# Spreading the expert-routing steps over new slots of the attention loop, with fp16 rank matmuls

A Trainium2 kernel in raw Bass, reviewed for correctness before it was run.

## The reference

~~~python
import numpy as np
import jax
import jax.numpy as jnp
def _softmax(x, axis=-1):
    return jax.nn.softmax(x, axis=axis)
def _gelu(x):
    return jax.nn.gelu(x, approximate=True)
def _silu(x):
    return jax.nn.silu(x)
def _sigmoid(x):
    return jax.nn.sigmoid(x)
def _layernorm(x, axis=-1, eps=1e-05):
    m = jnp.mean(x, axis=axis, keepdims=True)
    v = jnp.var(x, axis=axis, keepdims=True)
    return (x - m) / jnp.sqrt(v + eps)
def _scatter_add(tgt, idx, src, axis=0):
    return tgt.at[idx].add(src)
def _segment_sum(src, seg, n):
    return jax.ops.segment_sum(src, seg, n)
kernel_name = 'mk_flamingo_gated_d1_seqx_r4_fe80a8'
def setup_inputs(seed: int=0):
    np.random.seed(seed)
    _w = jnp.asarray
    def _rec_inputs():
        import jax
        import jax.numpy as jnp
        _rk = jax.random.key(seed)
        x = 0.002226 + 0.9996 * jax.random.normal(jax.random.fold_in(_rk, 1), (32, 112, 256), jnp.float32)
        _lenS = 112 - jax.random.randint(jax.random.fold_in(_rk, 7), (32,), 0, max(1, 112 // 4) + 1, jnp.int32)
        _lenS2 = 375 - jax.random.randint(jax.random.fold_in(_rk, 8), (32,), 0, max(1, 375 // 4) + 1, jnp.int32)
        _ctx_1024P = jax.random.normal(jax.random.fold_in(_rk, 11), (32, 16, 256), jnp.float32)
        _ctx_1024c = jax.random.dirichlet(jax.random.fold_in(_rk, 511), 0.3 * jnp.ones((16,), jnp.float32), (32, 375))
        _ctx_1024t = jnp.einsum('bsk,bkd->bsd', _ctx_1024c, _ctx_1024P)
        _ctx_1024t = _ctx_1024t * jax.lax.rsqrt(jnp.mean(jnp.square(_ctx_1024t)) + 1e-12) * 0.953939
        ctx_1024 = -7.10856e-05 + 0.999911 * (_ctx_1024t + 0.3 * jax.random.normal(jax.random.fold_in(_rk, 611), (32, 375, 256), jnp.float32))
        _validS = jnp.arange(112)[None, :] < _lenS[:, None]
        _validS2 = jnp.arange(375)[None, :] < _lenS2[:, None]
        _causal = jnp.tril(jnp.ones((112, 112), dtype=bool))
        mask_BxS2_bk0 = jnp.logical_not(jnp.broadcast_to(_validS2[:, :], (32, 375)))
        _g = jax.random.normal(jax.random.fold_in(_rk, 9001), (2, 1), jnp.float32)
        _g = jnp.sign(_g) * jnp.maximum(jnp.abs(_g), 1.0) + (_g == 0) * 1.0
        g_xattn = _g[0]
        g_ffn = _g[1]
        return (x, ctx_1024, mask_BxS2_bk0, g_xattn, g_ffn)
    x, ctx_1024, mask_BxS2_bk0, g_xattn, g_ffn = _rec_inputs()
    def _L0_xattn_setup():
        import jax, jax.numpy as jnp
        import numpy as np
        HEADS = 8
        DIM_HEAD = 64
        SCALE = DIM_HEAD ** (-0.5)
        LN_EPS = 1e-05
        NEG_INF = -1e+30
        def layernorm(x, gamma, beta):
            mu = jnp.mean(x, axis=-1, keepdims=True)
            var = jnp.var(x, axis=-1, keepdims=True)
            return (x - mu) * jax.lax.rsqrt(var + LN_EPS) * gamma + beta
        key = jax.random.key(seed)
        ks = jax.random.split(key, 8)
        b, f, n, d, inner = (8, 2048, 64, 256, HEADS * DIM_HEAD)
        x = jax.random.normal(ks[0], (b, f, d), dtype=jnp.float32)
        latents = jax.random.normal(ks[1], (b, n, d), dtype=jnp.float32)
        key_padding_mask = jax.random.randint(ks[2], (b, f), 0, 2) > 0
        s = 0.02
        return {'x': x, 'latents': latents, 'key_padding_mask': key_padding_mask, 'kv_gate': jnp.float32(-4.0), 'gamma_media': jnp.ones((d,), jnp.float32), 'beta_media': jnp.zeros((d,), jnp.float32), 'gamma_lat': jnp.ones((d,), jnp.float32), 'beta_lat': jnp.zeros((d,), jnp.float32), 'Wq': jax.random.normal(ks[3], (d, inner), jnp.float32) * s, 'Wk': jax.random.normal(ks[4], (d, inner), jnp.float32) * s, 'Wv': jax.random.normal(ks[5], (d, inner), jnp.float32) * s, 'Wout': jax.random.normal(ks[6], (inner, d), jnp.float32) * s}
    _L0_xattn_all = _L0_xattn_setup()
    _L0_xattn_in = {k: v for k, v in _L0_xattn_all.items() if k in ('kv_gate', 'gamma_media', 'beta_media', 'gamma_lat', 'beta_lat', 'Wq', 'Wk', 'Wv', 'Wout')}
    del _L0_xattn_all
    def _L0_ffn_setup():
        import jax, jax.numpy as jnp
        import numpy as np
        E, K = (8, 2)
        key = jax.random.key(seed)
        ks = jax.random.split(key, 5)
        B, S, H, I = (2, 256, 256, 1024)
        scale_h = 1.0 / np.sqrt(H)
        scale_i = 1.0 / np.sqrt(I)
        return {'hidden_states': jax.random.normal(ks[0], (B, S, H), jnp.float32), 'conf_w': jax.random.normal(ks[1], (E, H), jnp.float32) * 0.1 * scale_h, 'conf_b': jnp.zeros((E,), jnp.float32), 'gate_w': jax.random.normal(ks[2], (E, I, H), jnp.float32) * scale_h, 'up_w': jax.random.normal(ks[3], (E, I, H), jnp.float32) * scale_h, 'down_w': jax.random.normal(ks[4], (E, H, I), jnp.float32) * scale_i, 'wealth': jnp.ones((E,), jnp.float32)}
    _L0_ffn_all = _L0_ffn_setup()
    _L0_ffn_in = {k: v for k, v in _L0_ffn_all.items() if k in ('conf_w', 'conf_b', 'gate_w', 'up_w', 'down_w', 'wealth')}
    del _L0_ffn_all
    return {'x': x, 'ctx_1024': ctx_1024, 'mask_BxS2_bk0': mask_BxS2_bk0, 'g_xattn': g_xattn, 'g_ffn': g_ffn, 'L0_xattn_kv_gate': _L0_xattn_in['kv_gate'], 'L0_xattn_gamma_media': _L0_xattn_in['gamma_media'], 'L0_xattn_beta_media': _L0_xattn_in['beta_media'], 'L0_xattn_gamma_lat': _L0_xattn_in['gamma_lat'], 'L0_xattn_beta_lat': _L0_xattn_in['beta_lat'], 'L0_xattn_Wq': _L0_xattn_in['Wq'], 'L0_xattn_Wk': _L0_xattn_in['Wk'], 'L0_xattn_Wv': _L0_xattn_in['Wv'], 'L0_xattn_Wout': _L0_xattn_in['Wout'], 'L0_ffn_conf_w': _L0_ffn_in['conf_w'], 'L0_ffn_conf_b': _L0_ffn_in['conf_b'], 'L0_ffn_gate_w': _L0_ffn_in['gate_w'], 'L0_ffn_up_w': _L0_ffn_in['up_w'], 'L0_ffn_down_w': _L0_ffn_in['down_w'], 'L0_ffn_wealth': _L0_ffn_in['wealth']}
def reference(x, ctx_1024, mask_BxS2_bk0, g_xattn, g_ffn, L0_xattn_kv_gate, L0_xattn_gamma_media, L0_xattn_beta_media, L0_xattn_gamma_lat, L0_xattn_beta_lat, L0_xattn_Wq, L0_xattn_Wk, L0_xattn_Wv, L0_xattn_Wout, L0_ffn_conf_w, L0_ffn_conf_b, L0_ffn_gate_w, L0_ffn_up_w, L0_ffn_down_w, L0_ffn_wealth):
    import jax
    import jax.numpy as jnp
    def _L0_xattn_ref(x, latents, key_padding_mask, kv_gate, gamma_media, beta_media, gamma_lat, beta_lat, Wq, Wk, Wv, Wout):
        import jax, jax.numpy as jnp
        import numpy as np
        HEADS = 8
        DIM_HEAD = 64
        SCALE = DIM_HEAD ** (-0.5)
        LN_EPS = 1e-05
        NEG_INF = -1e+30
        def layernorm(x, gamma, beta):
            mu = jnp.mean(x, axis=-1, keepdims=True)
            var = jnp.var(x, axis=-1, keepdims=True)
            return (x - mu) * jax.lax.rsqrt(var + LN_EPS) * gamma + beta
        b, f, d = x.shape
        n = latents.shape[1]
        x = layernorm(x, gamma_media, beta_media)
        latents = layernorm(latents, gamma_lat, beta_lat)
        kv = jnp.concatenate((x, latents * kv_gate), axis=1)
        q = (latents @ Wq).reshape(b, n, HEADS, DIM_HEAD)
        k = (kv @ Wk).reshape(b, f + n, HEADS, DIM_HEAD)
        v = (kv @ Wv).reshape(b, f + n, HEADS, DIM_HEAD)
        sim = jnp.einsum('bqhd,bkhd->bhqk', q * SCALE, k)
        sim = sim - jax.lax.stop_gradient(jnp.max(sim, axis=-1, keepdims=True))
        valid_feat = ~key_padding_mask
        valid_full = jnp.concatenate((valid_feat, jnp.ones((b, n), dtype=bool)), axis=1)
        sim = jnp.where(valid_full[:, None, None, :], sim, NEG_INF)
        attn = jax.nn.softmax(sim, axis=-1)
        out = jnp.einsum('bhqk,bkhd->bqhd', attn, v).reshape(b, n, HEADS * DIM_HEAD)
        return out @ Wout
    def _L0_ffn_ref(hidden_states, conf_w, conf_b, gate_w, up_w, down_w, wealth):
        import jax, jax.numpy as jnp
        import numpy as np
        E, K = (8, 2)
        x = hidden_states
        confidences = jax.nn.sigmoid(jnp.einsum('bsh,eh->bse', x, conf_w) + conf_b)
        bids = confidences * wealth
        top_bids, selected_experts = jax.lax.top_k(bids, K)
        sorted_bids = -jnp.sort(-bids, axis=-1)
        payments = jnp.broadcast_to(sorted_bids[..., K:K + 1], top_bids.shape)
        routing_weights = jax.nn.softmax(top_bids, axis=-1)
        combine = jnp.sum(jax.nn.one_hot(selected_experts, E, dtype=x.dtype) * routing_weights[..., None], axis=2)
        def ffn(gw, uw, dw):
            g = jnp.einsum('bsh,ih->bsi', x, gw)
            u = jnp.einsum('bsh,ih->bsi', x, uw)
            return jnp.einsum('bsi,hi->bsh', jax.nn.silu(g) * u, dw)
        expert_out = jax.vmap(ffn)(gate_w, up_w, down_w)
        output = jnp.einsum('ebsh,bse->bsh', expert_out, combine)
        return output
    x = x + jnp.tanh(g_xattn[0]) * _L0_xattn_ref(ctx_1024, _layernorm(x, axis=-1), mask_BxS2_bk0, L0_xattn_kv_gate, L0_xattn_gamma_media, L0_xattn_beta_media, L0_xattn_gamma_lat, L0_xattn_beta_lat, L0_xattn_Wq, L0_xattn_Wk, L0_xattn_Wv, L0_xattn_Wout)
    x = x + jnp.tanh(g_ffn[0]) * _L0_ffn_ref(_layernorm(x, axis=-1), L0_ffn_conf_w, L0_ffn_conf_b, L0_ffn_gate_w, L0_ffn_up_w, L0_ffn_down_w, L0_ffn_wealth)
    return x
_drawn_inputs = setup_inputs
def setup_inputs(seed=0):
    import zlib
    import numpy as np
    out = dict(_drawn_inputs(seed))
    spreads = {'L0_xattn_gamma_media': (1.0, 0.6),
     'L0_xattn_beta_media': (0.0, 0.8),
     'L0_xattn_gamma_lat': (1.0, 0.6),
     'L0_xattn_beta_lat': (0.0, 0.535),
     'L0_ffn_conf_b': (0.0, 0.1),
     'L0_ffn_wealth': (1.0, 0.2)}
    factors = {'L0_xattn_Wq': 4.792, 'L0_xattn_Wk': 5.414}
    for name, (base, spread) in spreads.items():
        noise = np.random.default_rng([zlib.crc32(name.encode()), seed]).standard_normal(out[name].shape)
        drawn = base * np.exp(spread * noise) if base else spread * noise
        out[name] = jnp.asarray(drawn.astype(out[name].dtype))
    for name, factor in factors.items():
        out[name] = (out[name] * factor).astype(out[name].dtype)
    return out
~~~

## The kernel before

This version passed the check below.

Parts that the change does not touch are left out, as marked.

~~~python
from contextlib import ExitStack
import concourse.bass as bass
from concourse import mybir
F32 = mybir.dt.float32
F32R = mybir.dt.float32r
F16 = mybir.dt.float16
I32 = mybir.dt.int32
U8 = mybir.dt.uint8
ALU = mybir.AluOpType
ACT = mybir.ActivationFunctionType
AX = mybir.AxisListType
P = 128
B, S, D = 32, 112, 256
SC = 375
CJ, CP = 3, 125
KD = D // P
H, DH = 8, 64
INNER = H * DH
MB = INNER // P
NK = SC + S + 1
QC = NK
TC = NK + S
KC = 4
KR = NK // KC
E, I = 8, 1024
IB = I // P
SCALE = DH ** -0.5
EPS = 1e-5
NEG = -1e30
PQ, PZ, PK, PV_, NPIECE = 0, 2, 4, 4 + MB, 4 + MB + KC
PRO = 2 + NPIECE
QB = MB // 2
SLOT_PIECES = {0: [PQ, PQ + 1], 2: [PK, PK + 1], 3: [PK + 2], 4: [PK + 3, PV_], 5: [PV_ + 1], 6: [PV_ + 2], 7: [PV_ + 3]}
SLOTS = 3
LN_MAX = D ** 0.5
TOP = 2.0 ** 14
P_TOP = 2.0 ** 12
TOK = B * S
PAIRS = B // 2
PADT = -(-(2 * S + P - 1) // P)
CAP = TOK + PADT * P - 2 * S
NT = (2 * TOK + E * (P - 1)) // P
XROWS = E * CAP + P
XW = D + 2
WCOL = 3 * KD * I
WG, WU, WD = 0, KD * I, 2 * KD * I
WPB = B // E
WCH = WCOL // WPB
AHEAD = 4
assert AHEAD * P * E <= 2 * (TOK - 4 * S)
WLD, WAHEAD = 8, 2
ORDER = (0, 2, 3, 1, 4, 5, 6, 7)
QUADS = B // 4
RCHAIN = 20
QUAD_AT = {(1, 2): (0, 1), (1, 3): (2, 3), (1, 4): (4,), (1, 5): (5,), (1, 6): (6,), (1, 7): (7,),
           (2, 0): (8,), (2, 1): (9,), (2, 2): (10,), (2, 3): (11,), (2, 4): (12, 13),
           (3, 0): (16,), (3, 1): (17,), (3, 2): (18,), (3, 3): (19,), (3, 4): (20,)}
PAIR_AT = {(B - 1, 4): (0, 1, 2, 3), (B - 1, 5): (4, 5, 6), (B - 1, 6): (7, 8, 9), (B - 1, 7): (10, 11, 12, 13),
           (B, 3): (16, 17), (B, 4): (18, 19, 20),
           (B + 1, 2): (0, 1, 2, 3, 4), (B + 1, 3): (5, 6, 7, 8, 9), (B + 1, 4): (10, 11, 12, 13),
           (B + 1, 6): (16, 17), (B + 1, 7): (18, 19, 20)}
def build(nc, x, ctxt, mask, scal, lnw, wqkv, wout, confw, confbw, wffn, out):
    xs = nc.dram_tensor("routed_rows", (XROWS, XW), F32).ap()
    wsp = nc.dram_tensor("split_experts", (E, P, 2, WCOL), F32).ap()
    ctx = ExitStack()
    with ctx:
        def sem(name):
            return ctx.enter_context(nc.semaphore(name))
        def sb(name, shape, dt, stack=ctx):
            return stack.enter_context(nc.sbuf_tensor(name, shape, dt))
        def psum(name, shape, stack):
            return stack.enter_context(nc.psum_tensor(name, shape, F32))
        ident = sb("ident", [P, P], F32)
# ... lines 74 to 107 left out
        x1 = [sb(f"x1_{i}", [S, D], F32) for i in range(2)]
        filled = sb("filled", [S, E], F32)
        first_pref = sb("first_pref", [S, E], F32)
        tok_id = sb("tok_id", [S, 4], F32)
        zrow = sb("zrow", [S, 4, 2, XW], F32)
        lg = sb("lg", [S, 4, E], F32)
        ex = sb("ex", [S, 4, E], F32)
        bids = sb("bids", [S, 4, E], F32)
        tmp = sb("tmp", [S, 4, E], F32)
        top = sb("top", [S, 2, 4], F32)
        pick = sb("pick", [S, 4], F32)
        oh = sb("oh", [S, 2, 4, E], F32)
        both = sb("both", [S, 4, E], F32)
        gap = sb("gap", [S, 4], F32)
        gexp = sb("gexp", [S, 4], F32)
        w1 = sb("w1", [S, 4], F32)
        slot = sb("slot", [S, 4, E], F32)
        at_slot = sb("at_slot", [S, 2, 4, E], F32)
        slot_c = sb("slot_c", [S, 2, 4], F32)
        slot_i = sb("slot_i", [S, 2, 4], I32)
        pa = ExitStack()
        kT, v, qT = [None, None], [None, None], [None, None]
        kT[0] = sb("kT0", [P, 2, MB, NK], F16, pa)
        v[0] = sb("v0", [KR, 2, KC, INNER], F16, pa)
        qT[0] = sb("qT0", [P, 2, MB, P], F16, pa)
        zTs = [sb(f"zTs{i}", [P, 2, KD, TC], F16, pa) for i in range(2)]
        zT = sb("zT", [P, KD, TC], F32, pa)
        wr = sb("wr", [P, 4, KD * INNER], F32, pa)
        wparts = sb("wparts", [P, 2, WCH], F32R, pa)
        kT[1] = sb("kT1", [P, 2, MB, NK], F16, pa)
        v[1] = sb("v1", [KR, 2, KC, INNER], F16, pa)
        qT[1] = sb("qT1", [P, 2, MB, P], F16, pa)
        ws = sb("ws", [P, 2, 4, KD * INNER], F16, pa)
        lnv = sb("lnv", [P, 4, KD], F32, pa)
        lnkv = sb("lnkv", [P, 2, KD], F32, pa)
        confT = sb("confT", [P, KD, E], F32, pa)
        confb = sb("confb", [S, 2, E], F32, pa)
        ones = sb("ones", [P, P], F32, pa)
        lnsq = sb("lnsq", [P, 6, KD], F32, pa)
        sq = sb("sq", [P, 8], F32, pa)
        bound = sb("bound", [P, 5], F32, pa)
        small = sb("small", [P, 5], F32, pa)
        fit = sb("fit", [P, 5], F32, pa)
        held = sb("held", [P, 3], F32, pa)
        twice = sb("twice", [P, 2], F32, pa)
        undo = sb("undo", [P, 2], F32, pa)
        sim_undo = sb("sim_undo", [P, 1], F32, pa)
        earlier = sb("earlier", [S, S], F32, pa)
        iot = sb("iot", [P, 64], I32, pa)
        iot2 = sb("iot2", [1, 2, E, E], I32, pa)
        xc = [sb(f"xc{i}", [CP, CJ, D], F32, pa) for i in range(2)]
        xl = [sb(f"xl{i}", [S, D], F32, pa) for i in range(2)]
        xres = [sb(f"xres{i}", [S, D], F32, pa) for i in range(2)]
        mraw = [sb(f"mraw{i}", [S, SC], U8, pa) for i in range(2)]
        madd = [sb(f"madd{i}", [S, NK], F32, pa) for i in range(2)]
        bn = sb("bn", [P, 4, 6], F32, pa)
        mv = sb("mv", [P, 4, 2], F32, pa)
        rs = sb("rs", [P, 4], F32, pa)
        rs_t = sb("rs_t", [P, 4], F32, pa)
        shift = sb("shift", [P, 4], F32, pa)
        z = sb("z", [P, 4, D], F32, pa)
# ... lines 169 to 171 left out
        rsum = [sb(f"rsum{i}", [S, H], F32, pa) for i in range(2)]
        pT = [sb(f"pT{i}", [KR, 2, KC, P], F16, pa) for i in range(2)]
        rinv = sb("rinv", [S, H], F32, pa)
        ao = sb("ao", [S, INNER], F32, pa)
        aoT = sb("aoT", [P, 2, MB, S], F16, pa)
        bn1 = sb("bn1", [S, 6], F32, pa)
        mv1 = sb("mv1", [S, 2], F32, pa)
# ... lines 179 to 192 left out
        lg_P = tP[0:S, 480:480 + E]
        rank_P = ptP[1][0:S, :, S:S + E]
        tot_P = ptP[1][0:S, 0, S + E:S + 2 * E]
        pp.close()
        pa.close()
# ... lines 198 to 224 left out
        s_sim, s_max, s_exp, s_pt = sem("s_sim"), sem("s_max"), sem("s_exp"), sem("s_pt")
        s_pthi, s_ptlo, s_pv = sem("s_pthi"), sem("s_ptlo"), sem("s_pv")
        s_rinv, s_ao, s_aot, s_aohi, s_aolo, s_y, s_x1 = [sem(n) for n in (
            "s_rinv", "s_ao", "s_aot", "s_aohi", "s_aolo", "s_y", "s_x1")]
# ... lines 229 to 244 left out
        def apart(eng):
            eng.sem_inc(s_carry, 1)
        def holds(b, lo, hi):
            return lo <= b <= hi if isinstance(b, int) else True
        def seq(b, n):
# ... lines 250 to 256 left out
        def _(sp):
# ... lines 258 to 335 left out
            for n in range(SLOTS, E):
                last = sp.value_load(tile_end_i[0:1, n - SLOTS:n - SLOTS + 1], min_val=0, max_val=NT)
                sp.wait_ge(s_down, last + 1)
                apart(sp)
                load_expert(n)
# ... lines 341 to 343 left out
        def _(pool):
            nc.gpsimd.memset(ident[:, :], 0.0).then_inc(s_ident, 1)
            nc.gpsimd.memset(ones[:, :], 1.0).then_inc(s_ident, 1)
            nc.gpsimd.memset(minus_half[:, :], -0.5)
            for i in range(2):
# ... lines 349 to 404 left out
            def split_weights(b):
                pool.wait_ge(s_wst, 16 * (b + 1) if isinstance(b, int) else b * 16 + 16)
                need(pool, s_wput, b * 16)
                apart(pool)
# ... lines 409 to 506 left out
        def _(act):
# ... lines 508 to 521 left out
            for i in range(4):
                act.wait_ge(s_wld[i], 16)
                last = nc.scalar.activation(wsq[:, i, :], wr[:, i, :], ACT.Square, accum_out=sq[:, i:i + 1])
            last.then_inc(s_squares, 1)
            def weights_hi(i):
                act.wait_ge(s_fit, 1)
                nc.scalar.activation(ws[:, 0, i, :], wr[:, i, :], ACT.Copy, scale=fit[:, i:i + 1]).then_inc(s_wsplit, 1)
            def norm_rows(b, p, part):
                if part == 0:
                    act.wait_ge(s_rstd, b + 1)
                    need(act, s_piece, 0 if isinstance(b, int) and b == 0 else zseq(b - 1, KD - 1) + 1)
                    for i in range(2):
                        nc.scalar.activation(z[0:CP, i, :], xc[p][:, i, :], ACT.Identity, bias=shift[0:CP, i:i + 1], scale=rs[0:CP, i:i + 1])
                else:
                    nc.scalar.activation(z[0:CP, 2, :], xc[p][:, 2, :], ACT.Identity, bias=shift[0:CP, 2:3], scale=rs[0:CP, 2:3])
                    nc.scalar.activation(z[0:S, 3, :], xl[p][:, :], ACT.Identity, bias=shift[0:S, 3:4], scale=rs[0:S, 3:4]).then_inc(s_z, 1)
# ... lines 538 to 548 left out
            def piece_hi(b, p, n):
                act.wait_ge(s_piece, seq(b - 1, n) + 1)
                src = fP[n % 2]
                if n < PZ:
                    o, i = qT[p][:, 0, n * QB:(n + 1) * QB, 0:S], src[:, 0:QB * S].rearrange("p (m s) -> p m s", m=QB)
                elif n < PV_:
                    o, i = kT[p][:, 0, n - PK, :], src[:, 0:NK]
                else:
                    o, i = v[p][:, 0, n - PV_, :], src[0:KR, 0:INNER]
                nc.scalar.activation(o, i, ACT.Copy, scale=1.0 / TOP).then_inc(s_phi, 1)
# ... lines 559 to 564 left out
            def probs_hi(b, h):
                n = b * H + h
                act.wait_ge(s_pt, n + 1)
                need(act, s_pv, n - 1)
                nc.scalar.activation(pT[h % 2][:, 0, :, 0:S], ptP[h % 2][0:KR, :, 0:S], ACT.Copy, scale=P_TOP).then_inc(s_pthi, 1)
            def heads_out_hi(b):
                act.wait_ge(s_aot, b + 1)
# ... lines 572 to 586 left out
            def body(b, g, q):
                p = g % 2
                routing = holds(b, 5, B - 1)
                for h in range(H):
                    if h == 4 and holds(b, 1, B):
# ... lines 592 to 597 left out
                    if holds(b, 0, B - 2):
                        for n in SLOT_PIECES.get(h, []):
                            piece_hi(b + 1, 1 - p, n)
                    if h < 2 and holds(b, 1, B):
                        probs_hi(b - 1, H - 2 + h)
                    if h >= 2 and holds(b, 0, B - 1):
                        probs_hi(b, h - 2)
                    if holds(b, 0, B - 1):
                        exps(b, p, h)
                    if h == 7 and holds(b, 1, B):
                        norm2_out(b - 1)
                    if h in (5, 6) and holds(b, 0, B - 4):
                        norm_rows(b + 3, 1 - p, h - 5)
                    if h == 5 and holds(b, 4, B - 1):
                        copy_rows(b - 4, g, q - 1)
                    if h == 1 and g == 1 and routing:
                        route_exps(slice(0, 4), q * 4)
                    if h == 7 and g == 2 and routing:
                        route_gap(slice(0, 4), q - 1)
                    if isinstance(b, int) and b >= B - 1:
                        if (b, h) == (B - 1, 3):
                            route_exps(slice(0, 2), B - 2)
                        if (b, h) == (B, 1):
                            route_gap(slice(0, 2), QUADS - 1)
                            copy_rows(B - 4, 0, QUADS - 1)
                            copy_rows(B - 3, 1, QUADS - 1)
                        if (b, h) == (B, 5):
                            copy_rows(B - 2, 2, QUADS - 1)
                        if (b, h) == (B + 1, 1):
                            route_exps(slice(2, 4), B)
                            copy_rows(B - 1, 3, QUADS - 1)
                        if (b, h) == (B + 1, 5):
                            route_gap(slice(2, 4), QUADS)
            for part in range(2):
                norm_rows(0, 0, part)
# ... lines 633 to 640 left out
            for n in range(NPIECE):
                if n == PZ:
                    rows_out(1)
                    rows_hi(1, 1)
                elif n != PZ + 1:
                    piece_hi(0, 0, n)
            for part in range(2):
# ... lines 648 to 688 left out
        def _(dve):
# ... lines 690 to 701 left out
            def load_count(b, p, step):
                return (b // 2 + 1) * step if isinstance(b, int) else (b - p) * (step // 2) + step
            def norm_stats(b, p):
                dve.wait_ge(s_xc[p], load_count(b, p, 32))
# ... lines 706 to 721 left out
            def piece_lo(b, p, n):
                dve.wait_ge(s_phi, seq(b - 1, n) + 1)
                src = fP[n % 2]
                if n < PZ:
                    half = slice(n * QB, (n + 1) * QB)
                    o, hi, i = qT[p][:, 1, half, 0:S], qT[p][:, 0, half, 0:S], src[:, 0:QB * S].rearrange("p (m s) -> p m s", m=QB)
                elif n < PV_:
                    o, hi, i = kT[p][:, 1, n - PK, :], kT[p][:, 0, n - PK, :], src[:, 0:NK]
                else:
                    o, hi, i = v[p][:, 1, n - PV_, :], v[p][:, 0, n - PV_, :], src[0:KR, 0:INNER]
                nc.vector.scalar_tensor_tensor(out=o, in0=i, scalar=1.0 / TOP, in1=hi, op0=ALU.mult, op1=ALU.subtract).then_inc(s_plo, 1)
            def masked_max(b, p, h):
                n = b * H + h
# ... lines 735 to 741 left out
            def probs_lo(b, h):
                n = b * H + h
                dve.wait_ge(s_pthi, n + 1)
                nc.vector.scalar_tensor_tensor(out=pT[h % 2][:, 1, :, 0:S], in0=ptP[h % 2][0:KR, :, 0:S], scalar=P_TOP,
                                               in1=pT[h % 2][:, 0, :, 0:S], op0=ALU.mult, op1=ALU.subtract).then_inc(s_ptlo, 1)
# ... lines 747 to 777 left out
                return ap.unsqueeze(1).to_broadcast([S, rows.stop - rows.start, E])
            def per_batch(ap, rows):
                return ap.unsqueeze(2).to_broadcast([S, rows.stop - rows.start, E])
            chain = [0]
            def after_last(n):
                need(dve, s_route, n * RCHAIN + chain[0])
            def link(ins):
                chain[0] += 1
                ins.then_inc(s_route, 1)
            def route(n, rows, step):
                if step < 14:
                    choose(n, rows, step)
                elif step < 18:
                    weigh_choice(n, rows, step)
                else:
                    place(n, rows, step)
            def choose(n, rows, step):
                if step == 0:
                    chain[0] = 0
                    dve.wait_ge(s_rexp, n + 1)
                    link(nc.vector.tensor_scalar(tmp[:, rows, :], ex[:, rows, :], 1.0, None, ALU.add))
                    return
                after_last(n)
                c, m = (0, step - 3) if step < 8 else (1, step - 9)
                if step == 1:
                    link(nc.vector.reciprocal(bids[:, rows, :], tmp[:, rows, :]))
                elif step == 2:
                    link(nc.vector.tensor_tensor(bids[:, rows, :], bids[:, rows, :], per_expert(confb[:, 1, :], rows), ALU.mult))
                elif step == 8:
                    link(nc.vector.scalar_tensor_tensor(out=bids[:, rows, :], in0=oh[:, 0, rows, :], scalar=-3.0e38, in1=bids[:, rows, :],
                                                        op0=ALU.mult, op1=ALU.add))
                elif m == 0:
                    link(nc.vector.tensor_reduce(top[:, c, rows], bids[:, rows, :], AX.X, ALU.max))
                elif m == 1:
                    link(nc.vector.tensor_tensor(tmp[:, rows, :], bids[:, rows, :], per_batch(top[:, c, rows], rows), ALU.is_equal))
                elif m == 2:
                    link(nc.vector.tensor_tensor(tmp[:, rows, :], tmp[:, rows, :], per_expert(first_pref[:, :], rows), ALU.mult))
                elif m == 3:
                    link(nc.vector.tensor_reduce(pick[:, rows], tmp[:, rows, :], AX.X, ALU.max))
                else:
                    link(nc.vector.tensor_tensor(oh[:, c, rows, :], per_expert(first_pref[:, :], rows), per_batch(pick[:, rows], rows), ALU.is_equal))
                if step == 13:
                    after_last(n)
                    nc.vector.tensor_tensor(gap[:, rows], top[:, 1, rows], top[:, 0, rows], ALU.subtract)
                    nc.vector.tensor_tensor(both[:, rows, :], oh[:, 0, rows, :], oh[:, 1, rows, :], ALU.add).then_inc(s_oh, 1)
            def route_rank(n, rows):
                dve.wait_ge(s_rank, n + 1)
                link(nc.vector.tensor_tensor(slot[:, rows, :], rank_P[:, rows, :], per_expert(filled[:, :], rows), ALU.add))
                after_last(n)
                link(nc.vector.tensor_tensor(filled[:, :], filled[:, :], tot_P, ALU.add))
            def weigh_choice(n, rows, step):
                if step == 16:
                    dve.wait_ge(s_gexp, n + 1)
                    link(nc.vector.tensor_scalar(w1[:, rows], gexp[:, rows], 1.0, None, ALU.add))
                else:
                    after_last(n)
                    link(nc.vector.reciprocal(w1[:, rows], w1[:, rows]))
            def place(n, rows, step):
                after_last(n)
                width = rows.stop - rows.start
                if step == 18:
                    for half in range(2):
                        if rows.start <= half * 2 < rows.stop:
                            need(dve, s_scat[half], (QUADS - 1 if rows.stop - rows.start == 2 else n) * 64)
                    nc.vector.tensor_scalar(zrow[:, rows, 0, D + 1:D + 2], w1[:, rows].unsqueeze(2), gates[0:S, 1:2], None, ALU.mult)
                    nc.vector.scalar_tensor_tensor(out=zrow[:, rows, 1, D + 1:D + 2], in0=w1[:, rows].unsqueeze(2), scalar=gates[0:S, 1:2],
                                                   in1=gexp[:, rows].unsqueeze(2), op0=ALU.mult, op1=ALU.mult)
                    nc.vector.tensor_copy(zrow[:, rows, :, D:D + 1].bitcast(I32).rearrange("p g c w -> p g (c w)"),
                                          tok_id[:, rows].unsqueeze(2).to_broadcast([S, width, 2]))
                    link(nc.vector.tensor_tensor(at_slot[:, :, rows, :], oh[:, :, rows, :],
                                                 slot[:, rows, :].unsqueeze(1).to_broadcast([S, 2, width, E]), ALU.mult))
                elif step == 19:
                    if width == 4:
                        nc.vector.tensor_scalar(tok_id[:, :], tok_id[:, :], float(4 * S), None, ALU.add)
                    link(nc.vector.tensor_reduce(slot_c[:, :, rows], at_slot[:, :, rows, :], AX.X, ALU.add))
                    assert chain[0] == RCHAIN, chain[0]
                else:
                    nc.vector.tensor_copy(slot_i[:, :, rows], slot_c[:, :, rows]).then_inc(s_slots, 1)
            def over(ap):
                return ap.unsqueeze(1).to_broadcast([1, E, E])
            def count_rows():
                tlink(nc.vector.tensor_tensor(counts[:, :], filled[0:1, :], reg_off[:, :], ALU.subtract))
            def order_experts():
                need(dve, s_route, (QUADS - 1) * RCHAIN)
# ... lines 862 to 869 left out
                tlink(nc.vector.tensor_copy(order_i[:, :], order_f[:, :]))
                tlink(nc.vector.tensor_tensor(placed[:, :, :], at_place[:, :, :], over(reg_off[:, :]), ALU.mult))
                tlink(nc.vector.tensor_reduce(region[:, 0:E], placed[:, :, :], AX.X, ALU.add))
                tlink(nc.vector.tensor_scalar(first_f[:, :], turn[:, 0:AHEAD], float(P), region[:, 0:1], ALU.mult, ALU.add))
                nc.vector.tensor_copy(first_i[:, :], first_f[:, :]).then_inc(s_order, 1)
            def pad_rows():
                nc.vector.tensor_copy(pad_row_i[:, :], filled[0:1, :]).then_inc(s_padr, 1)
            tchain = [0]
            def tlink(ins):
                tchain[0] += 1
                ins.then_inc(s_tabch, 1)
                dve.wait_ge(s_tabch, tchain[0])
            def body(b, g, q):
                p = g % 2
                routing = holds(b, 5, B - 1)
                for h in range(H):
                    if h == 3 and holds(b, 1, B):
                        heads_out(b - 1, 1 - p)
                    if holds(b, 0, B - 1):
                        masked_max(b, p, h)
                    if h == 2 and holds(b, 1, B):
                        sums_inverse(b - 1, 1 - p)
                    if routing and (g, h) in QUAD_AT:
                        for step in QUAD_AT[(g, h)]:
                            route(q - 1, slice(0, 4), step)
                    if h == 1 and holds(b, 2, B + 1):
                        logits(b - 2, (g - 2) % 4)
                    if h == 1 and holds(b, 0, B - 3):
                        latents_out(b + 2)
                    if holds(b, 0, B - 2):
                        for n in SLOT_PIECES.get(h, []):
                            piece_lo(b + 1, 1 - p, n)
                    if h == 4 and holds(b, 1, B):
                        heads_out_lo(b - 1)
                    if h == 6 and holds(b, 1, B):
                        norm2(b - 1, (g - 1) % 4)
                    if h == 5 and g == 2 and routing:
                        dve.wait_ge(s_pthi, b * H + (h - 1))
                        route_rank(q - 1, slice(0, 4))
                    if isinstance(b, int) and (b, h) == (B, 3):
                        route_rank(QUADS - 1, slice(0, 2))
                        need(dve, s_route, (QUADS - 1) * RCHAIN + chain[0])
                        pad_rows()
                    if isinstance(b, int) and (b, h) == (B + 1, 5):
                        route_rank(QUADS, slice(2, 4))
                    if isinstance(b, int) and (b, h) in PAIR_AT:
                        for step in PAIR_AT[(b, h)]:
                            route(QUADS - 1 + (b == B + 1), slice(2, 4) if b == B + 1 else slice(0, 2), step)
                    if h < 2 and holds(b, 1, B):
                        probs_lo(b - 1, H - 2 + h)
                    if h >= 2 and holds(b, 0, B - 1):
# ... lines 921 to 956 left out
            slink(7, nc.vector.reciprocal(undo[:, :], twice[:, :]))
            nc.vector.tensor_scalar(sim_undo[:, :], undo[:, 0:1], -SCALE, None, ALU.mult)
            dve.wait_ge(s_gate, 1)
            nc.vector.tensor_scalar(gates[:, 0:1], gates[:, 0:1], undo[:, 1:2], None, ALU.mult).then_inc(s_fit, 1)
            weights_lo(0)
            dve.wait_ge(s_fit, 3)
            latents_out(0)
            weights_lo(1).then_inc(s_wready, 1)
            weights_lo(2)
            weights_lo(3).then_inc(s_wready, 1)
            norm_stats(2, 0)
            dve.wait_ge(s_const, 1)
            for n in range(NPIECE):
                if n == PZ:
                    latents_out(1)
                elif n != PZ + 1:
                    piece_lo(0, 0, n)
            for b in range(B + 2):
                body(b, b % 4, b // 4)
            def tile_lo(t, q):
                dve.wait_ge(s_xthi, t + 1)
                nc.vector.tensor_tensor(xT[q][:, 1, :, :], xP[:, :, :], xT[q][:, 0, :, :].bitcast(F32), ALU.subtract).then_inc(s_xtlo, 1)
            def gated(t, i):
                dve.wait_ge(s_silu, t * 2 + (i + 1))
                need(dve, s_at, (t - 1) * 2 + (i + 1))
# ... lines 982 to 1026 left out
            for t in range(59, NT + 1):
                step(t, t % 4)
        @block.tensor
        def _(pe):
            PARTS = [(0, 0), (0, 1), (1, 0)]
            def product(o, lhs, rhs, blocks):
                todo = [(k, a, c) for k in range(blocks) for a, c in PARTS]
                for n, (k, a, c) in enumerate(todo):
                    last = nc.tensor.matmul(o, lhs(k, a), rhs(k, c), start=n == 0, stop=n == len(todo) - 1)
                return last
            def weight(i):
                return ws[:, :, i, :].rearrange("p h (k c) -> p h k c", k=KD)
# ... lines 1039 to 1041 left out
            def rows_T(b):
                pe.wait_ge(s_z, b + 1)
                for k in range(KD):
                    bank_free(zseq(b, k))
                    for i in range(CJ):
                        nc.tensor.transpose(fP[k][:, i * CP:(i + 1) * CP], z[0:CP, i, k * P:(k + 1) * P], ident[0:CP, 0:CP])
                    nc.tensor.transpose(fP[k][:, SC:SC + S], z[0:S, 3, k * P:(k + 1) * P], ident[0:S, 0:S]).then_inc(s_piece, 1)
            def piece(b, p, n):
                if n == PQ:
# ... lines 1051 to 1053 left out
                if n < PZ:
                    for m in range(QB):
                        c = (n * QB + m) * P
                        last = product(o[:, m * S:(m + 1) * S], lambda k, a: weight(0)[:, a, k, c:c + P],
                                       lambda k, a: zTs[p][:, a, k, QC:QC + S], KD)
                elif n < PV_:
                    m = n - PK
                    last = product(o[:, 0:NK], lambda k, a: weight(1)[:, a, k, m * P:(m + 1) * P],
                                   lambda k, a: zTs[p][:, a, k, 0:NK], KD)
                else:
                    c = n - PV_
                    last = product(o[:, 0:INNER], lambda k, a: zTs[p][:, a, k, c * KR:c * KR + P],
                                   lambda k, a: weight(2)[:, a, k, :], KD)
                last.then_inc(s_piece, 1)
            def sims(b, p, h):
                n = b * H + h
                pe.wait_ge(s_plo, seq(b - 1, PK + h // 2) + 1)
                need(pe, s_max, n)
                for t, (a, c) in enumerate(PARTS):
                    for i in range(2):
                        r = slice(i * DH, (i + 1) * DH)
                        last = nc.tensor.matmul(simP[i][:, 0:NK], qT[p][r, a, h // 2, :], kT[p][r, c, h // 2, :],
                                                start=t == 0, stop=t == len(PARTS) - 1)
                        if t == len(PARTS) - 1:
                            last.then_inc(s_sim, 1)
            def probs_T(b, h):
                n = b * H + h
                pe.wait_ge(s_exp, n + 1)
                need(pe, s_ptlo, n - 1)
                for c in range(KC):
                    last = nc.tensor.transpose(ptP[h % 2][0:KR, c, 0:S], pr[h % 2][:, c * KR:(c + 1) * KR], ident[0:S, 0:S])
                last.then_inc(s_pt, 1)
            def values(b, p, h):
                n = b * H + h
# ... lines 1088 to 1093 left out
            def heads_T(b):
                pe.wait_ge(s_ao, b + 1)
                need(pe, s_z2c, b)
                for m in range(MB):
                    last = nc.tensor.transpose(aoT_P[:, m, :], ao[:, m * P:(m + 1) * P], ident[0:S, 0:S])
                last.then_inc(s_aot, 1)
            def out_proj(b):
                pe.wait_ge(s_aolo, b + 1)
                wo = ws[:, :, 3, :].rearrange("p h (m d) -> p h m d", m=MB)
                product(y_P, lambda k, a: aoT[:, a, k, :], lambda k, a: wo[:, a, k, :], MB).then_inc(s_y, 1)
            def norm2_T(b, g):
                pe.wait_ge(s_z2, b + 1)
                for k in range(KD):
                    last = nc.tensor.transpose(z2T_P[:, k, :], z2[g][:, k * P:(k + 1) * P], ident[0:S, 0:S])
                last.then_inc(s_z2t, 1)
            def confidences(b):
                pe.wait_ge(s_z2c, b + 1)
                need(pe, s_lg, b)
                for k in range(KD):
                    last = nc.tensor.matmul(lg_P, z2T[:, k, :], confT[:, k, :], start=k == 0, stop=k == KD - 1)
                last.then_inc(s_logit, 1)
            def ranks(n, lo, hi, busy):
                pe.wait_ge(s_oh, n + 1)
                pe.wait_ge(s_ptlo, busy)
                nc.tensor.matmul(rank_P[:, lo:hi, :], earlier[:, :], both[:, lo:hi, :], start=True, stop=False)
                for g in range(1, hi - lo):
                    nc.tensor.matmul(rank_P[:, lo + g:hi, :], ones[0:S, 0:S], both[:, lo:hi - g, :], start=False, stop=g == hi - lo - 1)
                for g in range(lo, hi):
                    last = nc.tensor.matmul(tot_P, ones[0:S, 0:S], both[:, g, :], start=g == lo, stop=g == hi - 1)
                last.then_inc(s_rank, 1)
            def body(b, g, q):
                p = g % 2
                for h in range(H):
                    if h % 2 == 0 and holds(b, 0, B - 1):
                        sims(b, p, h)
                    if h == 4 and holds(b, 1, B):
                        heads_T(b - 1)
                    if h == 1 and holds(b, 0, B - 3):
                        rows_T(b + 2)
                    if holds(b, 0, B - 2):
                        for n in SLOT_PIECES.get(h, []):
                            piece(b + 1, 1 - p, n)
                    if h == 5 and holds(b, 1, B):
                        out_proj(b - 1)
                    if h == 7 and holds(b, 1, B):
                        norm2_T(b - 1, (g - 1) % 4)
                    if h < 2 and holds(b, 1, B):
                        probs_T(b - 1, H - 2 + h)
                    if h == 5 and g == 2 and holds(b, 5, B - 1):
                        ranks(q - 1, 0, 4, b * H + 2)
                    if isinstance(b, int) and (b, h) == (B, 3):
                        ranks(QUADS - 1, 0, 2, B * H)
                    if isinstance(b, int) and (b, h) == (B + 1, 5):
                        ranks(QUADS, 2, 4, B * H)
                    if h >= 2 and holds(b, 0, B - 1):
                        probs_T(b, h - 2)
                    if h < 3 and holds(b, 1, B):
                        values(b - 1, 1 - p, H - 3 + h)
                    if h >= 3 and holds(b, 0, B - 1):
                        values(b, p, h - 3)
                    if h == 0 and holds(b, 2, B + 1):
                        confidences(b - 2)
            pe.wait_ge(s_const, 1)
            pe.wait_ge(s_squares, 1)
            nc.tensor.matmul(simP[0][:, 0:8], ones[:, :], sq[:, :], start=True, stop=True).then_inc(s_bound, 1)
            rows_T(0)
            pe.wait_ge(s_wready, 1)
            for n in range(NPIECE):
                if n == PZ:
                    rows_T(1)
                elif n != PZ + 1:
                    if n == PV_:
                        pe.wait_ge(s_wready, 2)
# ... lines 1167 to 1169 left out
            def tile_T(t, k):
                pe.wait_ge(s_xt[k], t // 4 * 16 + 16 if isinstance(t, int) else (t - k) * 4 + 16)
                need(pe, s_xtlo, t)
                for i in range(KD):
                    last = nc.tensor.transpose(xP[:, i, :], xt[k][:, i * P:(i + 1) * P], ident[:, :])
                last.then_inc(s_xtp, 1)
            def weights_of(slot_, a, off, n):
                return W2[:, bass.ds(slot_, 1), a, off:off + n].rearrange("p s c -> p (s c)")
            def gate_up(t, q, i, slot_):
# ... lines 1179 to 1181 left out
                for o, w in ((gP[i], WG), (uP[i], WU)):
                    last = product(o[:, :], lambda k, a: xT[q][:, a, k, :],
                                   lambda k, a: weights_of(slot_, a, w + k * I + i * 512, 512), KD)
                last.then_inc(s_gu, 1)
            def act_T(t, i):
                pe.wait_ge(s_act, t * 2 + (i + 1))
                need(pe, s_atlo, (t - 1) * 2 + (i + 1))
                for m in range(IB // 2):
                    last = nc.tensor.transpose(aP[i][:, m, :], act_h[i][:, m * P:(m + 1) * P], ident[:, :])
                last.then_inc(s_at, 1)
            def down(t, q, slot_):
                pe.wait_ge(s_atlo, t * 2 + 2)
# ... lines 1194 to 1196 left out
            def expert_of(t):
                ap = t_exp_i[0:1, t:t + 1] if isinstance(t, int) else t_exp_i[0:1, bass.ds(t, 1)]
                return pe.value_load(ap, min_val=0, max_val=E - 1)
            def weights_there(e, parts):
# ... lines 1201 to 1218 left out
            def steps(last_e, turns):
                last_slot = None if last_e is None else last_e % SLOTS
                for t, k in turns:
                    e = slot_ = None
# ... lines 1223 to 1235 left out
def kernel(**inputs):
# ... lines 1237 to 1259 left out
    aps = {k: nc.dram_tensor(k, w.shape, mybir.dt.from_np(w.dtype), kind="ExternalInput").ap() for k, w in data.items()}
    out = nc.dram_tensor("out", (TOK + P, D), F32, kind="ExternalOutput").ap()
# ... lines 1262 to 1265 left out
~~~

## The change

The change spreads the twenty vector steps that route four batches to experts more evenly over three loop trips. Small groups of steps now sit between the attention, projection and split work, counted by `todo` and placed by `QUAD_AT` and `LAST_QUAD_AT`. The rank read becomes step 14 of the same chain, and the rank matmuls and the gate exponential move to the start of the third trip so that their results are ready when the vector engine arrives. The rank matmuls take fp16 copies of the triangular and all-ones matrices, which hold 0 and 1 exactly, so they need only 16-bit operands.

~~~diff
--- before.py
+++ after.py
@@ -51,15 +51,17 @@
 WLD, WAHEAD = 8, 2
 ORDER = (0, 2, 3, 1, 4, 5, 6, 7)
 QUADS = B // 4
 RCHAIN = 20
-QUAD_AT = {(1, 2): (0, 1), (1, 3): (2, 3), (1, 4): (4,), (1, 5): (5,), (1, 6): (6,), (1, 7): (7,),
-           (2, 0): (8,), (2, 1): (9,), (2, 2): (10,), (2, 3): (11,), (2, 4): (12, 13),
-           (3, 0): (16,), (3, 1): (17,), (3, 2): (18,), (3, 3): (19,), (3, 4): (20,)}
-PAIR_AT = {(B - 1, 4): (0, 1, 2, 3), (B - 1, 5): (4, 5, 6), (B - 1, 6): (7, 8, 9), (B - 1, 7): (10, 11, 12, 13),
-           (B, 3): (16, 17), (B, 4): (18, 19, 20),
+QUAD_AT = {(1, 2): (1, 1, 0), (1, 4): (0, 1, 0), (1, 5): (0, 0, 2), (1, 6): (1, 0, 0), (1, 7): (1, 0, 0),
+           (2, 2): (1, 1, 0), (2, 4): (0, 1, 0), (2, 5): (0, 0, 2), (2, 6): (1, 0, 0), (2, 7): (1, 0, 0),
+           (3, 2): (1, 1, 0), (3, 4): (0, 1, 0), (3, 5): (0, 0, 2), (3, 6): (1, 0, 0)}
+LAST_QUAD_AT = {(3, 2): (1, 1, 0), (3, 3): (2, 0, 0), (3, 4): (1, 1, 0)}
+QUAD_STEPS = {1: 0, 2: 7, 3: 14}
+PAIR_AT = {(B - 1, 5): (0, 1, 2, 3), (B - 1, 6): (4, 5, 6, 7, 8), (B - 1, 7): (9, 10, 11, 12, 13),
+           (B, 3): (15, 16), (B, 4): (17, 18, 19),
            (B + 1, 2): (0, 1, 2, 3, 4), (B + 1, 3): (5, 6, 7, 8, 9), (B + 1, 4): (10, 11, 12, 13),
-           (B + 1, 6): (16, 17), (B + 1, 7): (18, 19, 20)}
+           (B + 1, 6): (15, 16), (B + 1, 7): (17, 18, 19)}
 def build(nc, x, ctxt, mask, scal, lnw, wqkv, wout, confw, confbw, wffn, out):
     xs = nc.dram_tensor("routed_rows", (XROWS, XW), F32).ap()
     wsp = nc.dram_tensor("split_experts", (E, P, 2, WCOL), F32).ap()
     ctx = ExitStack()
@@ -116,9 +118,9 @@
         tmp = sb("tmp", [S, 4, E], F32)
         top = sb("top", [S, 2, 4], F32)
         pick = sb("pick", [S, 4], F32)
         oh = sb("oh", [S, 2, 4, E], F32)
-        both = sb("both", [S, 4, E], F32)
+        both = sb("both", [S, 4, E], F16)
         gap = sb("gap", [S, 4], F32)
         gexp = sb("gexp", [S, 4], F32)
         w1 = sb("w1", [S, 4], F32)
         slot = sb("slot", [S, 4, E], F32)
@@ -152,8 +154,10 @@
         twice = sb("twice", [P, 2], F32, pa)
         undo = sb("undo", [P, 2], F32, pa)
         sim_undo = sb("sim_undo", [P, 1], F32, pa)
         earlier = sb("earlier", [S, S], F32, pa)
+        earlier_h = sb("earlier_h", [S, S], F16, pa)
+        ones_h = sb("ones_h", [S, S], F16, pa)
         iot = sb("iot", [P, 64], I32, pa)
         iot2 = sb("iot2", [1, 2, E, E], I32, pa)
         xc = [sb(f"xc{i}", [CP, CJ, D], F32, pa) for i in range(2)]
         xl = [sb(f"xl{i}", [S, D], F32, pa) for i in range(2)]
@@ -611,9 +615,9 @@
                     if h == 5 and holds(b, 4, B - 1):
                         copy_rows(b - 4, g, q - 1)
                     if h == 1 and g == 1 and routing:
                         route_exps(slice(0, 4), q * 4)
-                    if h == 7 and g == 2 and routing:
+                    if h == 1 and g == 3 and routing:
                         route_gap(slice(0, 4), q - 1)
                     if isinstance(b, int) and b >= B - 1:
                         if (b, h) == (B - 1, 3):
                             route_exps(slice(0, 2), B - 2)
@@ -786,9 +790,11 @@
                 ins.then_inc(s_route, 1)
             def route(n, rows, step):
                 if step < 14:
                     choose(n, rows, step)
-                elif step < 18:
+                elif step == 14:
+                    route_rank(n, rows)
+                elif step < 17:
                     weigh_choice(n, rows, step)
                 else:
                     place(n, rows, step)
             def choose(n, rows, step):
@@ -825,18 +831,18 @@
                 link(nc.vector.tensor_tensor(slot[:, rows, :], rank_P[:, rows, :], per_expert(filled[:, :], rows), ALU.add))
                 after_last(n)
                 link(nc.vector.tensor_tensor(filled[:, :], filled[:, :], tot_P, ALU.add))
             def weigh_choice(n, rows, step):
-                if step == 16:
+                if step == 15:
                     dve.wait_ge(s_gexp, n + 1)
                     link(nc.vector.tensor_scalar(w1[:, rows], gexp[:, rows], 1.0, None, ALU.add))
                 else:
                     after_last(n)
                     link(nc.vector.reciprocal(w1[:, rows], w1[:, rows]))
             def place(n, rows, step):
                 after_last(n)
                 width = rows.stop - rows.start
-                if step == 18:
+                if step == 17:
                     for half in range(2):
                         if rows.start <= half * 2 < rows.stop:
                             need(dve, s_scat[half], (QUADS - 1 if rows.stop - rows.start == 2 else n) * 64)
                     nc.vector.tensor_scalar(zrow[:, rows, 0, D + 1:D + 2], w1[:, rows].unsqueeze(2), gates[0:S, 1:2], None, ALU.mult)
@@ -845,9 +851,9 @@
                     nc.vector.tensor_copy(zrow[:, rows, :, D:D + 1].bitcast(I32).rearrange("p g c w -> p g (c w)"),
                                           tok_id[:, rows].unsqueeze(2).to_broadcast([S, width, 2]))
                     link(nc.vector.tensor_tensor(at_slot[:, :, rows, :], oh[:, :, rows, :],
                                                  slot[:, rows, :].unsqueeze(1).to_broadcast([S, 2, width, E]), ALU.mult))
-                elif step == 19:
+                elif step == 18:
                     if width == 4:
                         nc.vector.tensor_scalar(tok_id[:, :], tok_id[:, :], float(4 * S), None, ALU.add)
                     link(nc.vector.tensor_reduce(slot_c[:, :, rows], at_slot[:, :, rows, :], AX.X, ALU.add))
                     assert chain[0] == RCHAIN, chain[0]
@@ -878,35 +884,44 @@
             def tlink(ins):
                 tchain[0] += 1
                 ins.then_inc(s_tabch, 1)
                 dve.wait_ge(s_tabch, tchain[0])
+            todo = [0]
             def body(b, g, q):
                 p = g % 2
                 routing = holds(b, 5, B - 1)
+                if routing and g > 0:
+                    todo[0] = QUAD_STEPS[g]
                 for h in range(H):
+                    def route_some(point):
+                        at = LAST_QUAD_AT if b == B - 1 else QUAD_AT
+                        if routing and (g, h) in at:
+                            for _ in range(at[(g, h)][point]):
+                                route(q - 1, slice(0, 4), todo[0])
+                                todo[0] += 1
                     if h == 3 and holds(b, 1, B):
                         heads_out(b - 1, 1 - p)
                     if holds(b, 0, B - 1):
                         masked_max(b, p, h)
                     if h == 2 and holds(b, 1, B):
                         sums_inverse(b - 1, 1 - p)
-                    if routing and (g, h) in QUAD_AT:
-                        for step in QUAD_AT[(g, h)]:
-                            route(q - 1, slice(0, 4), step)
                     if h == 1 and holds(b, 2, B + 1):
                         logits(b - 2, (g - 2) % 4)
                     if h == 1 and holds(b, 0, B - 3):
                         latents_out(b + 2)
+                    route_some(0)
                     if holds(b, 0, B - 2):
                         for n in SLOT_PIECES.get(h, []):
                             piece_lo(b + 1, 1 - p, n)
+                            if n == SLOT_PIECES[h][0]:
+                                route_some(1)
+                    else:
+                        route_some(1)
                     if h == 4 and holds(b, 1, B):
                         heads_out_lo(b - 1)
                     if h == 6 and holds(b, 1, B):
                         norm2(b - 1, (g - 1) % 4)
-                    if h == 5 and g == 2 and routing:
-                        dve.wait_ge(s_pthi, b * H + (h - 1))
-                        route_rank(q - 1, slice(0, 4))
+                    route_some(2)
                     if isinstance(b, int) and (b, h) == (B, 3):
                         route_rank(QUADS - 1, slice(0, 2))
                         need(dve, s_route, (QUADS - 1) * RCHAIN + chain[0])
                         pad_rows()
@@ -965,8 +980,10 @@
             weights_lo(2)
             weights_lo(3).then_inc(s_wready, 1)
             norm_stats(2, 0)
             dve.wait_ge(s_const, 1)
+            nc.vector.tensor_copy(earlier_h[:, :], earlier[:, :])
+            nc.vector.memset(ones_h[:, :], 1.0)
             for n in range(NPIECE):
                 if n == PZ:
                     latents_out(1)
                 elif n != PZ + 1:
@@ -1114,13 +1131,13 @@
                 last.then_inc(s_logit, 1)
             def ranks(n, lo, hi, busy):
                 pe.wait_ge(s_oh, n + 1)
                 pe.wait_ge(s_ptlo, busy)
-                nc.tensor.matmul(rank_P[:, lo:hi, :], earlier[:, :], both[:, lo:hi, :], start=True, stop=False)
+                nc.tensor.matmul(rank_P[:, lo:hi, :], earlier_h[:, :], both[:, lo:hi, :], start=True, stop=False)
                 for g in range(1, hi - lo):
-                    nc.tensor.matmul(rank_P[:, lo + g:hi, :], ones[0:S, 0:S], both[:, lo:hi - g, :], start=False, stop=g == hi - lo - 1)
+                    nc.tensor.matmul(rank_P[:, lo + g:hi, :], ones_h[:, :], both[:, lo:hi - g, :], start=False, stop=g == hi - lo - 1)
                 for g in range(lo, hi):
-                    last = nc.tensor.matmul(tot_P, ones[0:S, 0:S], both[:, g, :], start=g == lo, stop=g == hi - 1)
+                    last = nc.tensor.matmul(tot_P, ones_h[:, :], both[:, g, :], start=g == lo, stop=g == hi - 1)
                 last.then_inc(s_rank, 1)
             def body(b, g, q):
                 p = g % 2
                 for h in range(H):
@@ -1138,10 +1155,10 @@
                     if h == 7 and holds(b, 1, B):
                         norm2_T(b - 1, (g - 1) % 4)
                     if h < 2 and holds(b, 1, B):
                         probs_T(b - 1, H - 2 + h)
-                    if h == 5 and g == 2 and holds(b, 5, B - 1):
-                        ranks(q - 1, 0, 4, b * H + 2)
+                    if h == 1 and g == 3 and holds(b, 5, B - 1):
+                        ranks(q - 1, 0, 4, (b - 1) * H + 6)
                     if isinstance(b, int) and (b, h) == (B, 3):
                         ranks(QUADS - 1, 0, 2, B * H)
                     if isinstance(b, int) and (b, h) == (B + 1, 5):
                         ranks(QUADS, 2, 4, B * H)
~~~

## The check

The check is the build for the chip, then a run in the instruction-level simulator with its race detector on. The run must end, and the outputs must be finite and agree with the reference within bounds. The ways it can end:

A. it passes
B. a data race: two accesses to the same memory (SBUF, PSUM or DRAM) that nothing orders, a PSUM bank conflict among them
C. a semaphore race: a wait that different increments can meet, or an increment or clear that is not ordered with a wait and can change what the wait sees
D. deadlock or hang: instructions wait on each other for ever, whether the build finds the cycle, the simulator stops, or the run times out
E. NaN or inf turns up in an output or on the way
F. wrong values: finite, but they differ from the reference by more than the check allows
G. a read of memory that was never written or still holds another tile's data, or an access out of bounds
H. the build refuses the kernel: no space, an operand or instruction that the hardware rules do not allow, or a check of the builder such as low-precision accumulation
I. the chip stops the program with an error

## The review, before the run

**Step counts.** In `QUAD_AT`, trip g=1 runs 2+1+2+1+1 = 7 steps, g=2 runs 7 and g=3 runs 6. That matches `QUAD_STEPS` 0, 7, 14 and gives steps 0 to 19. `LAST_QUAD_AT` gives 2+2+2 = 6. Links are 14 for choosing, 2 for `route_rank`, 2 for weighing and 2 for placing. That is 20, so the `RCHAIN` assertion holds. Every point-1 entry (h = 2, 4) has a piece to follow, or takes the `else` branch at b = 31. The last quad ends at (3,4), before the pair resets `chain[0]` at (31,5). Safe.

**Waits for progress.** Step 13 raises `s_oh` at DVE (g=2, h=7). PE `ranks` and ACT `route_gap` wait for it one trip later at h=1, and DVE reads their results at h=2. No cycle found.

**dtypes and numerics.** `both`, `earlier_h` and `ones_h` hold only 0 and 1, sums go to fp32 PSUM, and both operands are fp16. Exact. `earlier_h` and `ones_h` are written on DVE after `s_const`, long before the first `s_oh`, so PE reads written data.

**SBUF.** About 450 bytes per partition are added in the phase that already holds `earlier`. The `W2` overlay looks tolerant of this, though its lines are not all visible.

**PSUM bank of `ptP[1]`: least trust.** `rank_P = ptP[1][0:S, :, S:S + E]` and `tot_P` lie in the same tensor as the transposed probabilities of odd heads. Four 128-column fp32 chunks make exactly one 2 KiB bank. The columns are disjoint (0..111 against 112..127), but partitions and bank are the same. The Trainium skill's PSUM page says that two engines on one bank and quadrant collide even at disjoint columns, so ordering is needed for the whole bank.

In the old version `ranks` ran at h=5, before `probs_T(b, 3)`. The last user of `ptP[1]` was head 1, and `b * H + 2` waited for that head's `probs_lo`. That closed the bank.

Now PE at g=3, h=1 runs in this order:

- `probs_T(b - 1, H - 2 + h)` is `probs_T(b-1, 7)`. It writes `ptP[7 % 2] = ptP[1]` and raises `s_pt`.
- `ranks(q - 1, 0, 4, (b - 1) * H + 6)` then writes `ptP[1]` again.

`s_ptlo` reaches n+1 after head n, so `(b-1)*H + 6` says only that head 5 has been drained. `probs_T(b-1, 7)` already needed `s_ptlo >= n - 1 = (b-1)*H + 6`, so the new wait adds nothing. Covering head 7 would take `b * H`.

The first trip is b=7, where the wait is 54 and head 7's drain makes the count 56. `s_oh` does not help, because DVE raised it in the previous trip.

Once `s_pt` is up, ACT's `probs_hi(b-1, 7)` reads `ptP[1][0:KR, :, 0:S]`, then DVE's `probs_lo` reads the same bank. Meanwhile PE is free to issue the eight rank matmuls into it. No semaphore orders either read with those writes.

**The read side.** The old `dve.wait_ge(s_pthi, b * H + (h - 1))` is gone. At h=2 DVE has already passed `probs_lo(b-1, 7)`, so head 7 is clear of that read. For b ≤ 30, PE's next write, `probs_T(b, 1)`, follows piece PK+2. That piece appears to need the split of piece PK, which DVE issues after step 14. At b=31 there are no pieces, and `probs_T(31, 1)` needs only `s_exp` and `s_ptlo >= 248`. Neither covers `route_rank`, so a second bank overlap is open there.

Values would probably be right if timing were kind, since bytes do not overlap and the accumulation groups do not interleave. The fault is one of ordering.

Chances: A 12%, B 78%, C 2%, D 3%, E 0.5%, F 2%, G 1%, H 1%, I 0.5%.

Forecast: B.

## The result

The version failed with a data race.

~~~text
PsumBankConflict: PSUM bank conflict (core 0): Activation READ(ptP1) and the earlier PE WRITE(ptP1) both use PSUM bank 3, partitions 0-31, and nothing orders them: the earlier instruction is PE instruction #1855 and engine Activation is only synchronized with PE instructions through #1847. Two engines may not access one 2048-byte PSUM bank within the same 32-partition quadrant at the same time, reads included and whether or not their bytes overlap (here partitions 0-111 on PE and 0-121 on Activation): the bank is one single-ported RAM per partition and the hardware does not arbitrate. On trn2 the NEFF runs to completion and NRT reports TRAINIUM_NC_ERROR_TYPE_PSUM_COLLISION (NRT_EXEC_COMPLETED_WITH_ERR, code 1004), a colliding read can return corrupted data and a colliding Activation or DVE write is mostly dropped; measured for every pairing of a PE write, an Activation read or write and a DVE read or write in one block, clean across quadrants and across banks. Order the two with a semaphore wait, or put them on different banks. (neuron-cc's scheduler fences such pairs, in a pass concourse does not run; Tile serializes the accesses to each PSUM bank.)
Prior Instruction I-12927 :  PE Matmult out=[dt.float32@ptP1_set+120:[[512, 112], [1, 8]]] in=[dt.float16@both_set+24:[[32, 112], [1, 8]], dt.float16@ones_h_set:[[112, 112], [1, 112]]] start_tensor_calc=False stop_tensor_calc=True tile_size=(128, 128) tile_position=(0, 0)  update:S[s_rank]++1
Current Instruction I-3805 : ACT Activation wait:S[s_pv]>=54 out=[dt.float16@pT1_set:[[1024, 122], [128, 4], [1, 112]]] in=[dt.float32@ptP1_set:[[512, 122], [128, 4], [1, 112]], 0, 4096, 0] func=ActivationFunctionType.Copy  update:S[s_pthi]++1
~~~

## The repair

A later version passed the same check. Against the failing version:

~~~diff
--- before.py
+++ after.py
@@ -1148,26 +1148,28 @@
                     if h == 1 and holds(b, 0, B - 3):
                         rows_T(b + 2)
                     if holds(b, 0, B - 2):
                         for n in SLOT_PIECES.get(h, []):
                             piece(b + 1, 1 - p, n)
                     if h == 5 and holds(b, 1, B):
                         out_proj(b - 1)
                     if h == 7 and holds(b, 1, B):
                         norm2_T(b - 1, (g - 1) % 4)
+                    if h == 1 and g == 3 and holds(b, 5, B - 1):
+                        ranks(q - 1, 0, 4, (b - 1) * H + 6)
                     if h < 2 and holds(b, 1, B):
                         probs_T(b - 1, H - 2 + h)
-                    if h == 1 and g == 3 and holds(b, 5, B - 1):
-                        ranks(q - 1, 0, 4, (b - 1) * H + 6)
                     if isinstance(b, int) and (b, h) == (B, 3):
                         ranks(QUADS - 1, 0, 2, B * H)
                     if isinstance(b, int) and (b, h) == (B + 1, 5):
                         ranks(QUADS, 2, 4, B * H)
+                    if h == 3 and g == 3 and holds(b, 5, B - 1):
+                        pe.wait_ge(s_route, (q - 1) * RCHAIN + 16)
                     if h >= 2 and holds(b, 0, B - 1):
                         probs_T(b, h - 2)
                     if h < 3 and holds(b, 1, B):
                         values(b - 1, 1 - p, H - 3 + h)
                     if h >= 3 and holds(b, 0, B - 1):
                         values(b, p, h - 3)
                     if h == 0 and holds(b, 2, B + 1):
                         confidences(b - 2)
             pe.wait_ge(s_const, 1)
~~~

## Which parts matter

Each of these was run through the same check:

- only the part of the repair at lines 1157 to 1160 (from `if h < 2 and holds(b, 1, B):`) of the failing version: failed with a data race ("PsumBankConflict: PSUM bank conflict (core 0): PE WRITE(ptP1) and the earlier DVE READ(ptP1) both use PSUM bank 3, partitions 0-31, and nothing orders them: the earlier instruction is DVE instruction #1927 and engine PE is only synchronized with DVE instructions through #1923. Two engines may not access one 2048-byte PSUM bank within the same 32-partition quadrant at the same time, reads included and whether or not their bytes overlap (here partitions 0-111 on DVE and 0-121 on PE): the bank is one single-ported RAM per partition and the hardware does not")
- only the part of the repair at lines 1165 to 1165 (from `if h >= 2 and holds(b, 0, B - 1):`) of the failing version: failed with a data race, as before

## Why

**The bank.** `rank_P` and `tot_P` lie in columns 112 to 127 of the 128-column chunks of `ptP[1]`, the tensor that also takes the transposed probabilities of odd heads. The tool places it in PSUM bank 3. The columns are disjoint, but the bank and the partitions are shared.

**The order on the tensor engine.** The change moved `ranks` to h = 1, g = 3 and placed it after `probs_T(b - 1, H - 2 + h)`. At h = 1 that is `probs_T(b - 1, 7)`, which writes `ptP[1]`; its last transpose raises `s_pt`. The rank matmuls then write the same bank.

`probs_hi(b - 1, 7)` on the scalar engine waits only for that `s_pt` and for `s_pv`. It may therefore read the bank while the rank matmuls are still writing it.

**The wait that does not help.** `ranks` waits for `s_ptlo` at `(b - 1) * H + 6`, which says that heads 0 to 5 are drained. `probs_T(b - 1, 7)` already needed n - 1 = `(b - 1) * H + 6`. Head 7's drain would need `b * H`.

**Matching the message.** The reading instruction waits for `S[s_pv]>=54`. From `need(act, s_pv, n - 1)`, n = 55 = 6 * 8 + 7, so it is `probs_hi(6, 7)`, issued in trip b = 7, the first with g = 3 and routing on.

The prior instruction writes column 120 = S + E, reads `ones_h` and raises `s_rank`, so it is the last `tot_P` matmul. `ranks` issues 1 + 3 + 4 = 8 matmuls. The scalar engine is synchronized through #1847 and the conflict is with #1855, a gap of eight. That fits `s_pt` coming directly before them.

**The repair, first part.** `ranks` moves ahead of `probs_T(b - 1, 7)`. The bank's last user is then head 5, which `(b - 1) * H + 6` covers exactly. `s_pt` of head 7 is now raised by a later tensor instruction than the rank matmuls, so both of head 7's readers are ordered after them.

**The repair, second part.** With only the first part, the run fails between a tensor write and an earlier vector read of `ptP1`. That read fits `route_rank`, now at h = 2. The next write is `probs_T(b, 1)` at h = 3, which needs `s_ptlo` only up to `b * H`. That count is reached at `probs_lo(b - 1, 7)`, before `route_rank`.

The added `pe.wait_ge(s_route, (q - 1) * RCHAIN + 16)` counts 14 choosing links and the two of `route_rank`, so it covers the reads of `rank_P` and of `tot_P`.

**What the runs decide.** Each part alone fails: the first with the second conflict, the second with the conflict as before. Both are needed. They add real orderings, so they cure the fault and do not merely silence the check.

The fp16 operands, the step tables and the moved `route_gap` all stay in the passing version, and the dropped `s_pthi` wait stays out, so none of these had to be undone. The tables' new place for `route_rank`, with nothing put in place of the dropped wait, is what opened the second gap; the added wait closes it from the tensor engine's side.

**Not settled.** The trip of the second conflict is not shown. The code points to b = 31, where no pieces stand between. For earlier trips the order appears to rest on the bank wait of `piece`, whose lines are left out.

## On a chip

The fault can do harm on a chip. The Trainium skill's PSUM page says that a tensor write meeting a scalar or vector read in one bank and quadrant raises `PSUM_COLLISION`, ends the run with status 1004 and mostly gives the reader wrong data, even at disjoint columns. Here that could corrupt head 7's probabilities when the two overlap in time, and the second conflict could corrupt the ranks; no chip run of this kernel is shown.

## The review in hindsight

The review was right in letter, place and first trip. The deciding step was to compare two waits: "`probs_T(b-1, 7)` already needed `s_ptlo >= n - 1 = (b-1)*H + 6`, so the new wait adds nothing." With the order of the two calls on the tensor engine, it followed that head 7's readers and the rank matmuls were unordered, and the review gave b = 7 and an `s_ptlo` wait of 54. The message bears out the trip and the place: its wait of 54 is on another semaphore, `s_pv`, and gives n = 55, and its prior instruction is the last `tot_P` matmul.

It also found the second gap: "Neither covers `route_rank`, so a second bank overlap is open there." The run with only the first part of the repair shows a second conflict of that kind, a vector read followed by a tensor write in the same bank.

Its limit of that gap to b = 31 is supported by the code but not confirmed by a printed trip. It marked the earlier trips with "appears", which was fair, since the bank wait is left out.

## What to carry to other kernels

When a matmul that borrows spare columns of another tensor's PSUM bank moves in the program, list the bank's users again on every engine, before and after the new place. Compare the moved wait's count with what the instruction just before it already waited for; if it adds nothing, the readers of that instruction's result may still be in flight. Then check the other end: the next access to the bank from another engine, a read included, must be ordered after the completion of the last borrowed read.
